# Tensor engine warm-up: dummy matmuls at the start of the attention projection blocks and of the second expert block

A Trainium2 kernel in raw Bass, reviewed for correctness before it was run.

## The reference

~~~python
import numpy as np
import jax
import jax.numpy as jnp
def _softmax(x, axis=-1):
    return jax.nn.softmax(x, axis=axis)
def _gelu(x):
    return jax.nn.gelu(x, approximate=True)
def _silu(x):
    return jax.nn.silu(x)
def _sigmoid(x):
    return jax.nn.sigmoid(x)
def _layernorm(x, axis=-1, eps=1e-05):
    m = jnp.mean(x, axis=axis, keepdims=True)
    v = jnp.var(x, axis=axis, keepdims=True)
    return (x - m) / jnp.sqrt(v + eps)
def _scatter_add(tgt, idx, src, axis=0):
    return tgt.at[idx].add(src)
def _segment_sum(src, seg, n):
    return jax.ops.segment_sum(src, seg, n)
kernel_name = 'mk_macaron_d1_jaxref_r4_a06285'
def setup_inputs(seed: int=0):
    np.random.seed(seed)
    _w = jnp.asarray
    def _L0_attn_setup():
        import jax, jax.numpy as jnp
        import numpy as np
        B, N, D, H = (2, 512, 256, 8)
        HD = D // H
        EPS = 1e-06
        def _interleave(a, b):
            return jnp.stack([a, b], axis=2).reshape(a.shape[0], 2 * a.shape[1], a.shape[2], a.shape[3])
        def _l2norm(x):
            return x / jnp.sqrt(jnp.sum(x * x, axis=-1, keepdims=True) + EPS)
        def _dense_rnn(x, Wq, Wk, Wv, Wf1, Wf2, Wbeta, Wog1, Wog2, norm_w, Wo):
            b, n, d = x.shape
            q = jax.nn.silu(x @ Wq)
            k = jax.nn.silu(x @ Wk)
            v = jax.nn.silu(x @ Wv)
            f = x @ Wf1 @ Wf2
            log_f = jax.nn.log_sigmoid(f)
            beta = jax.nn.sigmoid(x @ Wbeta) * 2.0
            shp = (b, n, H, HD)
            q, k, v, log_f = (t.reshape(shp) for t in (q, k, v, log_f))
            k = _l2norm(k)
            k_ = -beta[..., None] * k
            zero = jnp.zeros(shp, x.dtype)
            gk = _interleave(log_f, zero)
            a = _interleave(k_ * jnp.exp(log_f), k_)
            bb = _interleave(k, k)
            kk = _interleave(zero, k)
            vv = _interleave(zero, v)
            qq = _interleave(zero, q)
            seq = tuple((jnp.moveaxis(t, 1, 0) for t in (gk, a, bb, kk, vv, qq)))
            S0 = jnp.zeros((b, H, HD, HD), x.dtype)
            def step(S, inp):
                g, a_t, b_t, k_t, v_t, q_t = inp
                bS = jnp.einsum('bhk,bhkv->bhv', b_t, S)
                S = jnp.exp(g)[..., None] * S + a_t[..., None] * bS[:, :, None, :] + k_t[..., None] * v_t[:, :, None, :]
                o = jnp.einsum('bhk,bhkv->bhv', q_t, S)
                return (S, o)
            _, o = jax.lax.scan(step, S0, seq)
            o = jnp.moveaxis(o, 0, 1)[:, 1::2]
            out = o.reshape(b, n, d)
            gate = x @ Wog1 @ Wog2
            y = out * jax.nn.sigmoid(gate)
            yh = y.reshape(b, n, H, HD)
            yh = yh / jnp.sqrt(jnp.mean(yh * yh, axis=-1, keepdims=True) + EPS)
            y = yh.reshape(b, n, d) * norm_w
            return y @ Wo
        key = jax.random.key(seed)
        ks = jax.random.split(key, 11)
        std = 0.02
        w = lambda k, shape: jax.random.normal(k, shape, dtype=jnp.float32) * std
        return {'x': jax.random.normal(ks[0], (B, N, D), dtype=jnp.float32), 'Wq': w(ks[1], (D, D)), 'Wk': w(ks[2], (D, D)), 'Wv': w(ks[3], (D, D)), 'Wf1': w(ks[4], (D, HD)), 'Wf2': w(ks[5], (HD, D)), 'Wbeta': w(ks[6], (D, H)), 'Wog1': w(ks[7], (D, HD)), 'Wog2': w(ks[8], (HD, D)), 'norm_w': jnp.ones((D,), dtype=jnp.float32), 'Wo': w(ks[9], (D, D))}
    _L0_attn_in = _L0_attn_setup()
    def _L0_ffn_setup():
        import jax, jax.numpy as jnp
        import numpy as np
        TOPK = 2
        key = jax.random.key(seed)
        k0, k1, k2, k3 = jax.random.split(key, 4)
        B, S, H, I, E = (4, 512, 256, 512, 8)
        return {'hidden_states': jax.random.normal(k0, (B, S, H), dtype=jnp.float32), 'w1': jax.random.normal(k1, (E, 2 * I, H), dtype=jnp.float32) * 0.02, 'w2': jax.random.normal(k2, (E, H, I), dtype=jnp.float32) * 0.02, 'router_w': jax.random.normal(k3, (E, H), dtype=jnp.float32) * 0.02}
    _L0_ffn_in = _L0_ffn_setup()
    _d = {'L0_attn_x': _L0_attn_in['x'], 'L0_attn_Wq': _L0_attn_in['Wq'], 'L0_attn_Wk': _L0_attn_in['Wk'], 'L0_attn_Wv': _L0_attn_in['Wv'], 'L0_attn_Wf1': _L0_attn_in['Wf1'], 'L0_attn_Wf2': _L0_attn_in['Wf2'], 'L0_attn_Wbeta': _L0_attn_in['Wbeta'], 'L0_attn_Wog1': _L0_attn_in['Wog1'], 'L0_attn_Wog2': _L0_attn_in['Wog2'], 'L0_attn_norm_w': _L0_attn_in['norm_w'], 'L0_attn_Wo': _L0_attn_in['Wo'], 'L0_ffn_w1': _L0_ffn_in['w1'], 'L0_ffn_w2': _L0_ffn_in['w2'], 'L0_ffn_router_w': _L0_ffn_in['router_w']}
    _x0 = _d['L0_attn_x']
    _d['L0_attn_x'] = jax.random.normal(jax.random.fold_in(jax.random.key(seed), 1), (4, 1024, 256), dtype=_x0.dtype)
    del _x0
    return _d
def reference(L0_attn_x, L0_attn_Wq, L0_attn_Wk, L0_attn_Wv, L0_attn_Wf1, L0_attn_Wf2, L0_attn_Wbeta, L0_attn_Wog1, L0_attn_Wog2, L0_attn_norm_w, L0_attn_Wo, L0_ffn_w1, L0_ffn_w2, L0_ffn_router_w):
    def _L0_attn_ref(x, Wq, Wk, Wv, Wf1, Wf2, Wbeta, Wog1, Wog2, norm_w, Wo):
        import jax, jax.numpy as jnp
        import numpy as np
        B, N, D, H = (2, 512, 256, 8)
        HD = D // H
        EPS = 1e-06
        def _interleave(a, b):
            return jnp.stack([a, b], axis=2).reshape(a.shape[0], 2 * a.shape[1], a.shape[2], a.shape[3])
        def _l2norm(x):
            return x / jnp.sqrt(jnp.sum(x * x, axis=-1, keepdims=True) + EPS)
        def _dense_rnn(x, Wq, Wk, Wv, Wf1, Wf2, Wbeta, Wog1, Wog2, norm_w, Wo):
            b, n, d = x.shape
            q = jax.nn.silu(x @ Wq)
            k = jax.nn.silu(x @ Wk)
            v = jax.nn.silu(x @ Wv)
            f = x @ Wf1 @ Wf2
            log_f = jax.nn.log_sigmoid(f)
            beta = jax.nn.sigmoid(x @ Wbeta) * 2.0
            shp = (b, n, H, HD)
            q, k, v, log_f = (t.reshape(shp) for t in (q, k, v, log_f))
            k = _l2norm(k)
            k_ = -beta[..., None] * k
            zero = jnp.zeros(shp, x.dtype)
            gk = _interleave(log_f, zero)
            a = _interleave(k_ * jnp.exp(log_f), k_)
            bb = _interleave(k, k)
            kk = _interleave(zero, k)
            vv = _interleave(zero, v)
            qq = _interleave(zero, q)
            seq = tuple((jnp.moveaxis(t, 1, 0) for t in (gk, a, bb, kk, vv, qq)))
            S0 = jnp.zeros((b, H, HD, HD), x.dtype)
            def step(S, inp):
                g, a_t, b_t, k_t, v_t, q_t = inp
                bS = jnp.einsum('bhk,bhkv->bhv', b_t, S)
                S = jnp.exp(g)[..., None] * S + a_t[..., None] * bS[:, :, None, :] + k_t[..., None] * v_t[:, :, None, :]
                o = jnp.einsum('bhk,bhkv->bhv', q_t, S)
                return (S, o)
            _, o = jax.lax.scan(step, S0, seq)
            o = jnp.moveaxis(o, 0, 1)[:, 1::2]
            out = o.reshape(b, n, d)
            gate = x @ Wog1 @ Wog2
            y = out * jax.nn.sigmoid(gate)
            yh = y.reshape(b, n, H, HD)
            yh = yh / jnp.sqrt(jnp.mean(yh * yh, axis=-1, keepdims=True) + EPS)
            y = yh.reshape(b, n, d) * norm_w
            return y @ Wo
        return _dense_rnn(x, Wq, Wk, Wv, Wf1, Wf2, Wbeta, Wog1, Wog2, norm_w, Wo)
    def _L0_ffn_ref(hidden_states, w1, w2, router_w):
        import jax, jax.numpy as jnp
        import numpy as np
        TOPK = 2
        orig_shape = hidden_states.shape
        H = orig_shape[-1]
        E = w1.shape[0]
        I = w2.shape[-1]
        dtype = hidden_states.dtype
        x = hidden_states.reshape(-1, H)
        gating = x @ router_w.T
        probs = jax.nn.softmax(gating.astype(jnp.float32), axis=-1)
        topk_weights, selected_experts = jax.lax.top_k(probs, TOPK)
        topk_weights = topk_weights.astype(dtype)
        out = jnp.zeros_like(x)
        for e in range(E):
            ew = jnp.sum(topk_weights * (selected_experts == e), axis=-1, keepdims=True)
            h = x @ w1[e].T
            gate = jax.nn.silu(h[:, :I])
            y = h[:, I:] * gate @ w2[e].T
            out = out + y * ew
        return out.reshape(orig_shape)
    x = L0_attn_x
    x = x + 0.5 * _L0_ffn_ref(_layernorm(x, axis=-1), L0_ffn_w1, L0_ffn_w2, L0_ffn_router_w)
    x = x + _L0_attn_ref(_layernorm(x, axis=-1), L0_attn_Wq, L0_attn_Wk, L0_attn_Wv, L0_attn_Wf1, L0_attn_Wf2, L0_attn_Wbeta, L0_attn_Wog1, L0_attn_Wog2, L0_attn_norm_w, L0_attn_Wo)
    x = x + 0.5 * _L0_ffn_ref(_layernorm(x, axis=-1), L0_ffn_w1, L0_ffn_w2, L0_ffn_router_w)
    return x
_drawn_inputs = setup_inputs
def setup_inputs(seed=0):
    import zlib
    import numpy as np
    out = dict(_drawn_inputs(seed))
    spreads = {'L0_attn_norm_w': (1.0, 0.2)}
    factors = {'L0_attn_Wf1': 8.0,
     'L0_attn_Wf2': 8.0,
     'L0_attn_Wbeta': 23.453,
     'L0_attn_Wog1': 8.0,
     'L0_attn_Wog2': 8.0,
     'L0_ffn_w1': 8.0,
     'L0_ffn_w2': 8.0,
     'L0_ffn_router_w': 8.0}
    for name, (base, spread) in spreads.items():
        noise = np.random.default_rng([zlib.crc32(name.encode()), seed]).standard_normal(out[name].shape)
        drawn = base * np.exp(spread * noise) if base else spread * noise
        out[name] = jnp.asarray(drawn.astype(out[name].dtype))
    for name, factor in factors.items():
        out[name] = (out[name] * factor).astype(out[name].dtype)
    return out
~~~

## The kernel before

This version passed the check below.

Parts that the change does not touch are left out, as marked.

~~~python
import numpy as np
from contextlib import ExitStack
from dataclasses import dataclass
import concourse.bass as bass
from concourse import mybir
F32 = mybir.dt.float32
I32 = mybir.dt.int32
U32 = mybir.dt.uint32
ALU = mybir.AluOpType
ACT = mybir.ActivationFunctionType
AX = mybir.AxisListType
P = 128
BATCH, SEQ, DIM = 4, 1024, 256
TOKENS = BATCH * SEQ
KCH = DIM // P
EXPERTS, INNER, TOPK = 8, 512, 2
TILES = TOKENS // P
ICH = INNER // P
LN_EPS = 1e-5
SLOTS = TOKENS * TOPK // P + EXPERTS - 1
PAIRS = SLOTS // 2
assert SLOTS == 2 * PAIRS + 1
SPARE_TILES = EXPERTS - 1
AHEAD = 10
READY = 4
ROOM = TOKENS + P
XS_SPARE = EXPERTS * ROOM
XS_ROWS = XS_SPARE + SPARE_TILES * P
XW = DIM + 4
SUM_ROWS = TOKENS + P
GROUPS = 4
GT = TOKENS // P // GROUPS
LEAD, CHOSEN = 2, GROUPS - 1
HEADS, HD = 8, 32
HQ = P // HD
CHAINS = (HEADS // HQ) * BATCH
RANK = 32
EPS = 1e-6
CT = 16
SUB = 2 * CT
UN = 16
PT = CT * UN
PASSES = SEQ // PT
GS = CT + 1
LEVELS = (8, 4, 2, 1)
LW, RW = 16, 24
LOW, PAIR = 3, 2
FE = 12 * CT // 2
E_OFF = [0]
for _T in LEVELS[:LOW]:
    E_OFF.append(E_OFF[-1] + UN * (8 // _T) * (2 * _T + 1))
HS = 33 * SUB
FG = 2 * RANK + HEADS
# ... lines 54 to 91 left out
CONSTS = {"ident": P, "lower": P, "ones": P, "row": 64 + 2 * EXPERTS + TOKENS // P + SLOTS, "part": 1 + GT, "headsum": P, "headcol": HD}
SHARED = sum(w for n, w in CONSTS.items() if not n.startswith("head"))
# ... lines 94 to 116 left out
class Routing(Counting):
    def __init__(self, table, lasting, sb, sem, banks, rw, ident, rows, slot_u):
        super().__init__(lasting, sem("r_own"))
        self.rw, self.ident, self.lower = rw, ident, lasting["lower"]
# ... lines 121 to 166 left out
    def logits_vector(self, dve, g):
# ... lines 168 to 170 left out
        r.link(dve, dve.tensor_reduce(r.tmax[:, :], logits, AX.X, ALU.max))
        dve.tensor_tensor(r.prob[:, :, :], logits, r.tmax[:, :].unsqueeze(2).to_broadcast([P, GT, EXPERTS]), ALU.subtract).then_inc(r.s_sub, 1)
    def choose_vector(self, dve, g, meanwhile=None):
        r = self
# ... lines 175 to 317 left out
    def count_tensor(self, pe, g):
# ... lines 319 to 322 left out
        flat = r.both[:, :, :].rearrange("p i e -> p (i e)")
        pe.matmul(r.p_c[g][0], r.lower[:, :], flat, start=True, stop=True).then_inc(r.s_cnt, 1)
        pe.matmul(r.p_c[g][1], r.ones[:, :], flat, start=True, stop=True).then_inc(r.s_cnt, 1)
def scatter(pool, rows, slot_u, xs, s_scat, tiles=range(GT)):
    for i in tiles:
# ... lines 328 to 407 left out
def ffn_first(nc, tag, x_in, x1, a, xs, pool_sems):
    with ExitStack() as ctx:
        sems = []
        def sb(name, shape, dt=F32):
            return ctx.enter_context(nc.sbuf_tensor(f"{tag}_{name}", shape, dt))
        def sem(name):
            sems.append(ctx.enter_context(nc.semaphore(f"{tag}_{name}")))
            return sems[-1]
        psum = [ctx.enter_context(nc.psum_tensor(f"{tag}_bank{i}", [P, 512], F32)) for i in range(8)]
        consts, lasting = constants(sb, SHARED)
        ident, rw = lasting["ident"], sb("rw", [P, KCH, EXPERTS])
        wts = Weights(sb, sem)
        table = Table(sb, sem, LEAD)
        s_cst, s_init, s_copy = sem("cst"), sem("init"), sem("copy")
        s_x = [sem(f"x{g}") for g in range(GROUPS)]
        x = [sb(f"x{i}", [P, GT, DIM]) for i in range(GROUPS)]
# ... lines 424 to 426 left out
        p_c = [(psum[4][:, 0:GT * EXPERTS], psum[5][:, 0:GT * EXPERTS])] * CHOSEN + [late_counts(psum)]
        r = Routing(table, lasting, sb, sem, (psum[0:2], p_g, p_c), rw, ident, [sb(f"rows{i}", [P, GT, XW]) for i in range(GROUPS)],
                    [sb(f"slot_u{i}", [P, TOPK, GT], U32) for i in range(GROUPS)])
        def first_sync(sp):
# ... lines 431 to 440 left out
            sp.wait_ge(table.s_zero, 2)
            spare_rows(sp, empty, xs, s_init)
            wts.load(sp, a, range(READY))
            sp.wait_ge(s_copy, 16 * BATCH * LEAD)
# ... lines 445 to 489 left out
        first = Front(first_sync, next_sync, first_vector, first_scalar, first_tensor, first_gpsimd)
        late = Late(r, CHOSEN, x[CHOSEN], s_x[CHOSEN], s_cst, 16 * 2, s_init, SPARE_TILES, empty, 16 * TOPK * GT * LEAD,
                    [LEAD, CHOSEN], Slots(None, None, 0, 1, 6, 8, 9, 13))
        experts(nc, sb, sem, psum, a, ident, table, wts, xs, x1, pool_sems, first, late, ahead)
        clear(nc, sems)
def ffn_second(nc, tag, a, table, x2, out, xs, pool_sems):
    with ExitStack() as ctx:
        sems = []
        def sb(name, shape, dt=F32):
            return ctx.enter_context(nc.sbuf_tensor(f"{tag}_{name}", shape, dt))
        def sem(name):
            sems.append(ctx.enter_context(nc.semaphore(f"{tag}_{name}")))
            return sems[-1]
        psum = [ctx.enter_context(nc.psum_tensor(f"{tag}_bank{i}", [P, 512], F32)) for i in range(8)]
        consts, lasting = constants(sb, SHARED)
        ident, rw, s_copy = lasting["ident"], sb("rw", [P, KCH, EXPERTS]), sem("copy")
        s_cst, s_x, s_init = sem("cst"), sem("x"), sem("init")
        x, empty = sb("x", [P, GT, DIM]), sb("empty", [P, XW])
        table.room(sb, sem)
        r = Routing(table, lasting, sb, sem, (psum[0:2], [late_gate(psum)], [late_counts(psum)]), rw, ident,
                    [sb("rows", [P, GT, XW])], [sb("slot_u", [P, TOPK, GT], U32)])
        def first_sync(sp):
            wts.load(sp, a, range(1))
            sp.dma_start(consts[:, :], a["consts"][:, 0:SHARED]).then_inc(s_cst, 16)
            sp.dma_start(rw[:, :, :], a["rwt"]).then_inc(s_cst, 16)
        def next_sync(sp, load):
            sp.wait_ge(wts.s, 32)
            for m in range(2, AHEAD + 2):
                load(m, m % 2)
            for b in range(BATCH):
                sp.dma_start(x[:, 2 * b:2 * b + 2, :], token_rows(x2, b * SEQ + CHOSEN * PT, PT // P)).then_inc(s_x, 16)
            wts.load(sp, a, range(1, EXPERTS))
        def first_scalar(act):
            act.preload_act_table_set("silu_and_others")
        def first_tensor(pe):
            pe.wait_ge(s_cst, 16 * 2)
        def first_gpsimd(pool):
            pool.wait_ge(s_cst, 16 * 2)
            table.empty(pool, empty, lasting["part"][:, 0:1])
            pool.wait_ge(s_x, 16 * BATCH)
        def copy_out(sp):
            for g in range(GROUPS):
                rows = slice(g * TOKENS // GROUPS, (g + 1) * TOKENS // GROUPS)
                sp.dma_start(out[rows, :].rearrange("(p i) d -> p (i d)", p=P),
                             x2[rows, :].rearrange("(p i) d -> p (i d)", p=P)).then_inc(s_copy, 16)
            sp.wait_ge(s_copy, 16 * GROUPS)
        wts = Weights(sb, sem)
        first = Front(first_sync, next_sync, None, first_scalar, first_tensor, first_gpsimd)
        late = Late(r, 0, x, s_x, s_cst, 16 * 2, s_init, 0, empty, 16 * TOPK * GT * PASSES,
                    [0], Slots(2, 4, 6, 7, 12, 14, 15, 19))
        ahead = [sb(f"ahead{i}", [P, XW])[:, :] for i in range(AHEAD)]
        experts(nc, sb, sem, psum, a, ident, table, wts, xs, x2, pool_sems, first, late, ahead, copy_out)
        clear(nc, sems)
def late_gate(psum):
    return psum[7][:, 0:GT * EXPERTS]
def late_counts(psum):
    return psum[7][:, P:P + GT * EXPERTS], psum[7][:, 2 * P:2 * P + GT * EXPERTS]
@dataclass
class Front:
    sync: object
    next_sync: object
    vector: object
    scalar: object
    tensor: object
    gpsimd: object
@dataclass
class Late:
    r: object
    g: int
    x: object
    s_x: object
    s_cst: object
    constants: int
    s_init: object
    spares: int
    empty: object
    scattered: int
    groups: list
    slots: object
@dataclass
class Slots:
    stats: object
    moments: object
    rows: int
    turns: int
# ... lines 575 to 588 left out
def token_rows(t, first, count):
    return t[first:first + count * P, :].rearrange("(i p) d -> p i d", p=P)
def experts(nc, sb, sem, psum, a, ident, table, wts, xs, total, pool_sems, first_of, late, rows_ahead, finish=None):
    rows = [sb(f"tile{i}", [P, XW]) for i in range(2)]
    ahead = len(rows_ahead)
# ... lines 594 to 613 left out
    def tile(m, b):
        return rows_ahead[m] if early(m, ahead - 2) else rows[b][:, :]
    def arrived(eng, m, j, b):
        if early(m, ahead - 2):
            eng.wait_ge(s_ahead[m], 16)
        else:
            eng.wait_ge(s_in[b], 16 * j + (16 - 8 * ahead))
    def fetch(eng, copy, m, b, half):
# ... lines 622 to 624 left out
        copy(half_now[half][b][:, :, :], src.rearrange("p e k f -> p (e k) f")).then_inc(s_now[half], 1)
    with nc.Block(no_gpsimd_drain=True) as block:
        @block.sync
        def _(sp):
            def load(m, b):
# ... lines 630 to 632 left out
                t = sp.value_load(table.tile[0:1, bass.ds(m, 1)], min_val=0, max_val=XS_SPARE // P + SPARE_TILES - 1)
                sp.dma_start(tile(m, b), xs[bass.ds(t * P, P), :]).then_inc(s_ahead[m] if early(m, ahead - 2) else s_in[b], 16)
            first_of.sync(sp)
            sp.wait_ge(table.s_tab, 2)
# ... lines 637 to 644 left out
            for e in range(EXPERTS):
                load(full - EXPERTS + e, e % 2)
                table.tail_rows(sp, e, late.empty, xs, late.s_init)
            sp.wait_ge(late.s_init, 16 * (late.spares + EXPERTS))
            sp.wait_ge(pool_sems["late"], gathered)
            sp.wait_ge(table.s_tab, 4)
# ... lines 651 to 659 left out
        def _(pe):
            def turn_rows(m, j, b):
# ... lines 662 to 664 left out
                for k in range(KCH):
                    t = pe.transpose(p_x[:, k * P:(k + 1) * P], tile(m, b)[:, k * P:(k + 1) * P], ident[:, :])
                t.then_inc(s_xT, 1)
            def up(m, b, half):
                pe.wait_ge(s_now[half], m + 1)
                if half == 0:
                    pe.wait_ge(s_xTs, m + 1)
                    if not early(m):
                        pe.wait_ge(s_act, m - 1)
                bank = (p_g if half == 0 else p_u)[b]
                for i in range(ICH):
                    for k in range(KCH):
                        t = pe.matmul(bank[:, i * P:(i + 1) * P],
                                      half_now[half][b][:, k, i * P:(i + 1) * P],
                                      rowsT[b][:, k * P:(k + 1) * P], start=(k == 0), stop=(k == KCH - 1))
                t.then_inc(s_g if half == 0 else s_u, 1)
            def down(m, b, e):
                pe.wait_ge(s_act, m + 1)
# ... lines 683 to 725 left out
        def _(act):
# ... lines 727 to 759 left out
            with act.Fori(full // 2 - 1, PAIRS) as j:
                for b in range(2):
                    step(2 * j + b, b)
            step(SLOTS - 1, 0, last=True)
        @block.vector
        def _(dve):
# ... lines 766 to 783 left out
            def step(m, j, b, last=False):
# ... lines 785 to 789 left out
                if not (isinstance(m, int) and m == 0):
                    weigh(m - 1, j if b == 1 else j - 1, 1 - b)
                if not last:
                    meta(m + 1, j + (b == 1), 1 - b)
# ... lines 794 to 833 left out
            with dve.Fori((at.ranks + 5) // 2 + 1, PAIRS) as j:
                for b in range(2):
                    step(2 * j + b, j, b)
            step(SLOTS - 1, PAIRS, 0, last=True)
            weigh(SLOTS - 1, PAIRS, 0)
        @block.gpsimd
        def _(pool):
            def step(m, j, b):
                pool.wait_ge(s_ys, m + 1)
                if not (isinstance(m, int) and m == 0):
                    pool.wait_ge(s_out[1 - b], 16 * j if b == 0 else 16 * j + 16)
                pool.sem_inc(s_go, 1)
                pool.indirect_dma_start(total, bass.IndirectOffsetOnAxis(ap=place[b][:, 0:1], axis=0), yout[b][:, :], None,
# ... lines 847 to 854 left out
            last = (at.scatters + GT + 1) // 2
            for m in range(2 * last):
                for n in late.groups[:-1]:
                    route(m, n, 0)
                route(m, g, at.scatters)
                step(m, m // 2, m % 2)
            with pool.Fori(last, PAIRS) as j:
                for b in range(2):
                    step(2 * j + b, j, b)
            step(SLOTS - 1, PAIRS, 0)
            for b in range(2):
                pool.wait_ge(s_out[b], 16 * (PAIRS + 1 - b))
def attn_constants():
    c = {}
    p = np.arange(P)
    sel = np.zeros((HEADS, 2, P), np.float32)
    for g in range(2):
        sel[g * HQ + p // HD, g, p] = -1.0
    c["negsel"] = sel.reshape(HEADS, 2 * P)
    return c
@dataclass
class Setup:
    sync: object
    scalar: object
    vector: object
    vector_end: object
    s_const: object
    s_w: object
    loads: int
def attn(nc, x1, x2, xs, w, f_scr, table, pool_sems):
    cst = w
    with ExitStack() as ctx:
        def last(name, shape, dt=F32):
            return ctx.enter_context(nc.sbuf_tensor(f"at_{name}", shape, dt))
        kept = []
        psum = [ctx.enter_context(nc.psum_tensor(f"at_bank{i}", [P, 512], F32)) for i in range(2)]
        wide = ctx.enter_context(nc.psum_tensor("at_wide", [P, 1024], F32))
        psum += [wide[:, 0:512], wide[:, 512:1024]]
        psum += [ctx.enter_context(nc.psum_tensor(f"at_bank{i}", [P, 512], F32)) for i in range(4, 8)]
        wq, wk, wv, wo = (last(n, [P, KCH, DIM]) for n in ("wq", "wk", "wv", "wo"))
        nw, rw = last("nw", [P, KCH]), last("rw", [P, KCH, EXPERTS])
        wcat = last("wcat", [P, KCH, FG])
        wrank = last("wrank", [P, DIM])
        consts, lasting = constants(last, sum(CONSTS.values()))
        ident, headsum, headcol = (lasting[n] for n in ("ident", "headsum", "headcol"))
        epsk, eps4 = last("epsk", [P, 1]), last("eps4", [P, 1])
        mask = last("mask", [P, UN * GS])
        v, gt = (last(n, [P, CHAINS, PT]) for n in ("v", "gt"))
        kfk = last("kfk", [P, 1 + CHAINS, PT])
        kf, k = kfk[:, 0, :], kfk[:, 1:1 + CHAINS, :]
        qb = last("qb", [P, 2, CHAINS, PT])
        kb, q = qb[:, 0, :, :], qb[:, 1, :, :]
        eg, ek = last("eg", [P, CHAINS, UN * GS]), last("ek", [P, CHAINS, UN * GS])
        lf = ek
        fg = last("fg", [FG, BATCH * PT])
        kept_rows, kept_slots = last("kept_rows", [P, GT, XW]), last("kept_slots", [P, TOPK, GT], U32)
        xT = gt[:, :, :].rearrange("p (k c) t -> p k (c t)", k=KCH)
        S = last("S", [P, CHAINS, HD])
        ta = last("ta", [P, UN, CHAINS, SUB + CT])
        for n in ("w", "const", "init", "stat", "in0", "in1"):
            kept.append(ctx.enter_context(nc.semaphore(f"at_{n}")))
        s_w, s_const, s_init, s_stat, *s_x = kept
        begin = ctx.enter_context(ExitStack())
        first_rows = {n: begin.enter_context(nc.sbuf_tensor(f"begin_{n}", [P, BATCH * PT // P, DIM], F32)) for n in ("xa", "ya")}
        first_rows["stats"] = begin.enter_context(nc.sbuf_tensor("begin_stats", [P, BATCH * PT // P, 6], F32))
        loads = 16 * 10
        def setup_sync(sp):
            for b in range(BATCH):
                sp.dma_start(first_rows["xa"][:, 2 * b:2 * b + 2, :], token_rows(x1, b * SEQ, PT // P)).then_inc(s_x[b // 2], 16)
            sp.dma_start(consts[:, :], cst["consts"]).then_inc(s_const, 16)
            for dst, src in ((wcat, "wcat"), (wk, "wk"), (rw, "rwt")):
                sp.dma_start(dst[:, :, :], w[src]).then_inc(s_w, 16)
            sp.dma_start(nw[:, :], w["nw"]).then_inc(s_w, 16)
            sp.wait_ge(s_w, loads)
        def setup_scalar(act):
            act.dma_start(wrank[0:RANK, :], w["wf2"]).then_inc(s_w, 16)
            act.dma_start(wrank[RANK:2 * RANK, :], w["wog2"]).then_inc(s_w, 16)
            act.dma_start(wrank[2 * RANK:FG, :], cst["negsel"]).then_inc(s_w, 16)
            for h in range(2):
                act.wait_ge(s_x[h], 16 * BATCH // 2)
            for dst, src in ((wq, "wq"), (wv, "wv"), (wo, "wo")):
                act.dma_start(dst[:, :, :], w[src]).then_inc(s_w, 16)
            act.wait_ge(s_init, 1)
        def setup_vector(dve):
            dve.memset(epsk[:, :], EPS)
            dve.memset(eps4[:, :], 4 * EPS)
            dve.memset(mask[:, :], 1.0).then_inc(s_init, 1)
            dve.wait_ge(s_init, 1)
            dve.memset(mask[:, :].rearrange("p (u s) -> p u s", s=GS)[:, :, 0:1], 0.0)
            dve.memset(S[:, :, :], 0.0)
            xa, stats = first_rows["xa"], first_rows["stats"]
            for h in range(2):
                dve.wait_ge(s_x[h], 16 * BATCH // 2)
                for i in range(h * BATCH * PT // P // 2, (h + 1) * BATCH * PT // P // 2):
                    dve.bn_stats(stats[:, i, :], xa[:, i, :]).then_inc(s_stat, 1)
            dve.wait_ge(s_stat, BATCH * PT // P)
        def setup_vector_end(dve):
            dve.memset(kept_rows[:, :, :], 0.0)
            dve.wait_ge(s_const, 16)
            k0 = 64 + 2 * EXPERTS
            dve.tensor_scalar(kept_slots[:, :, :].rearrange("p c i -> p (c i)"), lasting["row"][:, k0:k0 + TOPK * GT],
                              lasting["part"][:, 0:1], float(XS_ROWS), ALU.add, ALU.add)
            dve.wait_ge(s_w, loads)
            for c in range(KCH):
                dve.tensor_scalar(wo[:, c, :], wo[:, c, :], nw[:, c:c + 1], None, ALU.mult)
            Routing.start(dve, table, lasting)
        setup = Setup(setup_sync, setup_scalar, setup_vector, setup_vector_end, s_const, s_w, loads)
        env = locals()
        def emission(tag):
            scope, sems = ExitStack(), []
            def sb(name, shape, dt=F32, at=scope):
                return at.enter_context(nc.sbuf_tensor(f"{tag}_{name}", shape, dt))
            def sem(name):
                sems.append(scope.enter_context(nc.semaphore(f"{tag}_{name}")))
                return sems[-1]
            return scope, sb, sem, sems
        def routing(sb, sem, banks):
            return Routing(table, lasting, sb, sem, banks, rw, ident, [kept_rows], [kept_slots])
        def fetched(sem):
            b = dict.fromkeys(("o", "xr", "xa", "ya", "stats"))
            b.update({n: sem(n) for n in ("pre", "nxt")})
            return b
        def rows(sb, b, a_sb, tm, begins):
            NT = BATCH * PT // P
            flat = a_sb[:, :, :].rearrange("p g c -> p (g c)")
            b["o"] = tm[:, 0:CHAINS * PT].rearrange("p (c t) -> p c t", c=CHAINS)
            b["xa"], b["xr"] = (flat[:, i * NT * DIM:(i + 1) * NT * DIM].rearrange("p (i d) -> p i d", i=NT) for i in range(2))
            if begins:
                b["stats"] = sb("stats", [P, NT, 6])
        def one(tag, s, nxt):
            scope, sb, sem, sems = emission(tag)
            with scope:
                b = fetched(sem)
                a_sb, tm = sb("a_sb", [P, CHAINS * UN, PAIR * RW]), sb("tm", [P, HQ * HS])
                rows(sb, b, a_sb, tm, nxt is not None)
                decays_and_triangles(nc, sb, sem, psum, s, nxt, env, b, a_sb, tm)
                with ExitStack() as z:
                    if nxt is not None:
                        b["ya"] = sb("ya", [P, BATCH * PT // P, DIM], at=z)
                    between(nc, sb, sem, psum, s, nxt, env, b, routing)
                clear(nc, sems)
        scope, sb, sem, sems = emission("begin")
        with scope:
            between(nc, sb, sem, psum, None, 0, env, {"o": None, "xr": None, **first_rows}, routing, setup)
            clear(nc, sems)
        begin.close()
# ... lines 1001 to 1004 left out
QUARTERS = [(g, c) for g in range(2) for c in range(2)]
BY_TIME = [(g, c) for c in range(2) for g in range(2)]
def both(t, g, c):
    return t[:, g * BATCH + 2 * c:g * BATCH + 2 * c + 2, :].rearrange("p c t -> p (c t)")
def between(nc, sb, sem, psum, prev, nxt, env, z, routing, setup=None):
    (x2, xs, wq, wk, wo, wcat, wrank, ident, headsum, epsk, eps4, k, q, kb, gt, xT, fg, lf, table, pool_sems) = (
        env[n] for n in ("x2 xs wq wk wo wcat wrank ident headsum epsk eps4 k q kb gt xT fg lf table pool_sems").split())
    o, xr, xa, ya, stats = (z[n] for n in ("o", "xr", "xa", "ya", "stats"))
    ends, begins = prev is not None, nxt is not None
    routes = ends and begins
    NT = BATCH * PT // P
    JOBS = [(t, w, g, c) for t, w in ((k, wk), (q, wq)) for g, c in QUARTERS]
    SQUARES = [psum[i] for i in (3, 2, 0, 1)]
    def rows(t, n, b, first=0):
        return t[bass.ds(first + b * SEQ + n * PT, PT), :].rearrange("(i p) d -> p i d", p=P)
    with ExitStack() as scope:
# ... lines 1021 to 1036 left out
        with nc.Block() as block:
            @block.sync
            def _(sp):
                stores = 0
                if setup is not None:
                    setup.sync(sp)
                if ends:
                    for b in range(BATCH):
                        sp.wait_ge(s_out, 2 * b + 2)
                        sp.dma_start(rows(x2, prev, b), xr[:, 2 * b:2 * b + 2, :]).then_inc(s_st, 16)
                        stores += 16
                if stores:
                    sp.wait_ge(s_st, stores)
            @block.gpsimd
            def _(pool):
                if ends:
                    for j, (g, c) in enumerate(BY_TIME):
                        pool.wait_ge(s_y, j + 1)
                        pool.tensor_tensor(sqy[j][:, :], both(o, g, c), both(o, g, c), ALU.mult).then_inc(s_sqy, 1)
                if begins:
                    for j, (g, c) in enumerate(QUARTERS):
                        pool.wait_ge(s_ev, j + 1)
                        pool.tensor_tensor(sqk[j][:, :], both(k, g, c), both(k, g, c), ALU.mult).then_inc(s_sq, 1)
            @block.tensor
            def _(pe):
                def job(j):
                    t, w, g, c = JOBS[j]
                    if j >= 3:
                        pe.wait_ge(s_ev, j - 2)
                    for kc in range(KCH):
                        i = pe.matmul(psum[j % 3][:, :], w[:, kc, g * P:(g + 1) * P], xT[:, kc, c * 512:(c + 1) * 512],
                                      start=(kc == 0), stop=(kc == KCH - 1))
                    i.then_inc(s_mm, 1)
                if setup is not None:
                    pe.wait_ge(setup.s_const, 16)
                for first in (0, 2):
                    for j in range(first, first + 2) if ends else ():
                        pe.wait_ge(s_sqy, j + 1)
                        pe.matmul(psum[4 + j][:, :], headsum[:, :], sqy[j][:, :], start=True, stop=True).then_inc(s_ssy, 1)
                    for i in range(2 * first, 2 * first + 4) if begins else ():
                        pe.wait_ge(s_xn, i + 1)
                        if i >= 2:
                            pe.wait_ge(s_xt, i - 1)
                        for c in range(KCH):
                            t = pe.transpose(psum[i % 2][:, c * P:(c + 1) * P], xn[:, i, c * P:(c + 1) * P], ident[:, :])
                        t.then_inc(s_tr, 1)
                if begins:
                    if setup is not None:
                        pe.wait_ge(setup.s_w, setup.loads)
                    for c in range(2):
                        pe.wait_ge(s_xt, NT // 2 * (c + 1))
                        for kc in range(KCH):
                            t = pe.matmul(psum[2 + c][0:FG, :], wcat[:, kc, :], xT[:, kc, c * 512:(c + 1) * 512],
                                          start=(kc == 0), stop=(kc == KCH - 1))
                        t.then_inc(s_fg, 1)
                if ends:
                    for i in range(NT):
                        b, half = i // 2, i % 2
                        if i % (NT // 2) == 0:
                            pe.wait_ge(s_yn, 2 + 2 * (i // (NT // 2)))
                        if i >= 2:
                            pe.wait_ge(s_out, i - 1)
                        for g in range(2):
                            t = pe.matmul(psum[i % 2][:, 0:DIM], o[:, g * BATCH + b, half * P:(half + 1) * P], wo[:, g, :], start=(g == 0), stop=(g == 1))
                        t.then_inc(s_wo, 1)
                if begins:
                    pe.wait_ge(s_fgc, 2)
                    for j, (g, c) in enumerate(QUARTERS):
                        if ends:
                            pe.wait_ge(s_ly, j + 1)
                        pe.matmul(psum[4 + j][:, :], wrank[0:RANK, g * P:(g + 1) * P], fg[0:RANK, c * 512:(c + 1) * 512],
                                  start=True, stop=True).then_inc(s_f, 1)
                if routes:
                    r.gate_tensor(pe, 0)
# ... lines 1111 to 1115 left out
                if begins:
                    for j in range(4, 8):
                        job(j)
                    for j in range(4):
                        pe.wait_ge(s_sq, j + 1)
                        pe.wait_ge(s_ev, min(j + 5, 8))
                        if j == 0 and ends:
                            pe.wait_ge(r.s_rows, 1)
                        pe.matmul(SQUARES[j][:, :], headsum[:, :], sqk[j][:, :], start=True, stop=True).then_inc(s_ss, 1)
                    pe.wait_ge(s_beta, 1)
                    for j, (g, c) in enumerate(QUARTERS):
                        pe.wait_ge(s_lf, j + 1)
                        pe.matmul(psum[4 + j][:, :], wrank[2 * RANK:FG, g * P:(g + 1) * P], fg[2 * RANK:FG, c * 512:(c + 1) * 512],
                                  start=True, stop=True).then_inc(s_bb, 1)
            @block.scalar
            def _(act):
# ... lines 1132 to 1138 left out
                act.preload_act_table_set("natural_log_exp_and_others")
                if setup is not None:
                    setup.scalar(act)
                if begins:
                    act.wait_ge(s_var, 1)
# ... lines 1144 to 1158 left out
                for first in (0, 2):
# ... lines 1160 to 1162 left out
                    if begins and ends:
                        act.wait_ge(s_y, first + 2)
                    for i in range(2 * first, 2 * first + 4) if begins else ():
                        turn(i)
                    if ends and first == 2 and begins:
# ... lines 1168 to 1181 left out
                if routes:
                    r.turn_scalar(act, 0, spare=lambda i: decayed(i) if i < 4 else log1p(i - 4))
                    r.choose_scalar(act, 0)
                elif begins:
# ... lines 1186 to 1275 left out
def decays_and_triangles(nc, sb, sem, psum, s, nxt, env, z, a_sb, tm):
    (k, kf, kfk, q, kb, qb, lf, eg, ek, mask, headcol, f_scr) = (
        env[n] for n in "k kf kfk q kb qb lf eg ek mask headcol f_scr".split())
    HALVES = CHAINS // 2
    with ExitStack() as outer:
# ... lines 1281 to 1290 left out
        with ExitStack() as scope:
# ... lines 1292 to 1304 left out
            HG = UN // 2 * GS
            gx = [psum[i][:, 0:UN * GS].rearrange("p (u s) -> p u s", s=GS) for i in range(2)]
            pmask = [psum[i][:, UN * GS:UN * GS + HG] for i in range(2)]
            E = env["wide"]
# ... lines 1309 to 1314 left out
            def level(t, l):
                T = LEVELS[l]
# ... lines 1317 to 1319 left out
            def pairs(l, half):
                T = LEVELS[l]
                e = E[:, E_OFF[l] + half * T:E_OFF[l] + half * T + 1]
                return bass.AP(tensor=e.tensor, offset=e.offset, ap=[list(e.ap[0]), [(2 * T + 1) * (8 // T), UN], [2 * T + 1, 8 // T], [1, T], [1, 2]])
            def after(l):
                T = LEVELS[l]
# ... lines 1326 to 1332 left out
            with nc.Block() as block:
                @block.vector
                def _(dve):
                    def decay(n):
                        b, c = n % 2, chain(n)
                        if n < 2:
                            dve.tensor_copy(pmask[b], mask[:, 0:HG]).then_inc(s_pm, 1)
                            dve.wait_ge(s_pm, n + 1)
                        else:
# ... lines 1342 to 1347 left out
                    def differences(n):
# ... lines 1349 to 1356 left out
                        dve.tensor_tensor(ek[:, c, :].rearrange("p (u s) -> p u s", s=GS),
                                          gs[b][:, :, CT:GS].to_broadcast([P, UN, GS]), gx[b], ALU.subtract).then_inc(s_d, 1)
                    def keys(n):
                        c = chain(n)
# ... lines 1361 to 1363 left out
                        for l in (1, 2, 0):
                            T = LEVELS[l]
# ... lines 1366 to 1392 left out
                def _(pool):
                    def two(t, c):
                        return t[:, c, :].rearrange("p (n r) -> p n r", r=2)
                    for n in range(CHAINS):
# ... lines 1397 to 1402 left out
                        NB = PT // 2
# ... lines 1404 to 1407 left out
                        pool.tensor_tensor(late[:, :, :], qb[:, :, c, :].rearrange("p a (n r) -> p a n r", r=2)[:, :, :, 1],
                                           f2[:, :, 1].unsqueeze(1).to_broadcast([P, 2, NB]), ALU.mult).then_inc(s_lt, 1)
                        if n >= 2:
                            pool.wait_ge(s_ts, n - 1)
# ... lines 1412 to 1423 left out
                def _(act):
# ... lines 1425 to 1440 left out
                    def exps(n):
# ... lines 1442 to 1445 left out
                        for l in (1, 2, 0):
                            T = LEVELS[l]
# ... lines 1448 to 1534 left out
def invert_and_scan(nc, scope, sb, sem, psum, s, nxt, env, z, a_sb, a_top, tk, s_tk, tm):
# ... lines 1536 to 1546 left out
    VALUES = [(t, g, c) for t in (v, gt) for g, c in QUARTERS]
    KEYS, GROUPS = 4 * LOW, 6 * LOW
    SIZES = (2, 4, 8, 16)
    SMALL = sum(2 * (2 * m - 1) for m in SIZES[:-1])
    TERMS = ((0, 1, 3, 5, 7, 9, 11, 15, 13), (0, 1, 2, 3, 5, 7, 9, 11, 15, 13))
    FORMED = ((1, 5, 8, 11, 14, 17, 20, 22, 23), (1, 2, 3, 7, 10, 13, 16, 19, 21, 22))
    REUSED = ({7: 1, 8: 2, 10: 3, 12: 4, 14: 5}, {7: 1, 8: 2, 9: 3, 10: 4, 12: 5, 14: 6})
    PARTS = len(TERMS[0])
# ... lines 1555 to 1573 left out
    def runs(n):
        level, gq = place(n)
        T = LEVELS[level]
# ... lines 1577 to 1665 left out
    with nc.Block() as block:
        @block.gpsimd
        def _(pool):
# ... lines 1669 to 1673 left out
            steps.open_gpsimd(pool, 1)
            pool.wait_ge(env["pool_sems"]["scat"], (s + 1) * (16 * TOPK * GT))
            steps.gpsimd(pool)
        @block.sync
# ... lines 1678 to 1681 left out
        def _(pe):
# ... lines 1683 to 1699 left out
            def total(p, y):
# ... lines 1701 to 1707 left out
                else:
                    H = CT // 2
# ... lines 1710 to 1723 left out
            def gate(j):
                t, g, c = VALUES[j]
                pe.wait_ge(s_vale, j - 3)
                pe.matmul(psum[j][:, :], wrank[RANK:2 * RANK, g * P:(g + 1) * P], fg[RANK:2 * RANK, c * 512:(c + 1) * 512],
                          start=True, stop=True).then_inc(s_val, 1)
            for n in range(KEYS):
                forth(n)
# ... lines 1731 to 1845 left out
def scan(sem, psum, s, env, z, nxt, home0, home1, home2, home3):
    k, q, kb, v, eg, ek, ta, S, ident = (env[n] for n in "k q kb v eg ek ta S ident".split())
    o, xa, stats, s_pre, s_nxt = (z[n] for n in ("o", "xa", "stats", "pre", "nxt"))
    NT = BATCH * PT // P
    HC = CHAINS // 2
    KQ = SUB + CT
    RO = KQ + SUB
# ... lines 1853 to 1858 left out
    ROWS = [(CHAINS, KQ), (CHAINS, SUB), (CHAINS, CT * 2)]
    HALF = (HC, SUB)
# ... lines 1861 to 1875 left out
    STAT = 6
    def sync(sp):
        if nxt is not None:
            for b in range(BATCH):
                sp.dma_start(xa[:, 2 * b:2 * b + 2, :], pass_rows(env["x1"], nxt, b)).then_inc(s_nxt, 16)
        for b in range(BATCH):
            sp.wait_ge(s_S[1], 2 * b + 5)
            sp.dma_start(z["xr"][:, 2 * b:2 * b + 2, :], pass_rows(env["x1"], s, b)).then_inc(s_pre, 16)
        sp.wait_ge(s_pre, 16 * BATCH)
    def stage(pool, u, b, first):
# ... lines 1886 to 1907 left out
    def tensor(pe):
        def step(u, b):
# ... lines 1910 to 1914 left out
            for f in range(2):
# ... lines 1916 to 1921 left out
                tiles(lambda c, r: pe.matmul(b_p[f][r, c, 0:KQ], S[r, ch + c, :], kq[b][r, ch + c, :],
                                             start=(c == 0), stop=False, skip_group_check=True)).then_inc(s_r[f], 1)
            for f in range(2):
                ch = HC * f
# ... lines 1926 to 1929 left out
                tiles(lambda c, r: pe.matmul(b_u[f][r, c * HD:(c + 1) * HD], tu[b][r, ch + c, :], R[f][r, c, :],
                                             start=True, stop=True)).then_inc(s_u[f], 1)
            for f in range(2):
                ch = HC * f
# ... lines 1934 to 1937 left out
                tiles(lambda c, r: pe.matmul(b_p[f][r, c, SUB:RO], U[f][r, c, :], ar[b][r, ch + c, :],
                                             start=False, stop=(c == HC - 1), skip_group_check=True)).then_inc(s_d[f], 1)
            spin(128)
        def spin(columns):
            pe.matmul(psum[7][:, 0:columns], ident[:, :], ident[:, 0:1].to_broadcast([P, columns]), start=True, stop=True)
        with pe.Fori(0, UN // 2) as j:
# ... lines 1944 to 1974 left out
    def vector(dve):
# ... lines 1976 to 1978 left out
        def step(u, b, last, row=None):
            for f in range(2):
# ... lines 1981 to 1988 left out
                dve.wait_ge(s_S[f], u + 1)
                dve.tensor_tensor(D[f][:, :, :], S[:, ch, :], eg[:, ch, bass.ds(u * GS + CT, 1)].to_broadcast([P, HC, HD]), ALU.mult).then_inc(s_dec[f], 1)
            if not last:
                turn(u + 1, 1 - b)
# ... lines 1993 to 2021 left out
def pool_dma_semaphores(nc, ctx, tag):
    return {n: ctx.enter_context(nc.semaphore(f"{tag}_{n}")) for n in ("scat", "late", "out0", "out1")}
def macaron(nc, a, x, out):
    def scratch(name, shape):
        return nc.dram_tensor(name, shape, F32, kind="Internal").ap()
    with ExitStack() as ctx:
# ... lines 2028 to 2031 left out
        def sb(name, shape, dt=F32):
            return ctx.enter_context(nc.sbuf_tensor(f"table_{name}", shape, dt))
        table = Table(sb, lambda n: ctx.enter_context(nc.semaphore(f"table_{n}")), CHOSEN)
# ... lines 2035 to 2050 left out
def kernel(**inputs):
# ... lines 2052 to 2055 left out
    for name, a in layouts({k: np.asarray(v) for k, v in inputs.items()}).items():
        a = np.ascontiguousarray(a)
        arrays[f"in_{name}_dram"] = a
        aps[name] = nc.dram_tensor(f"in_{name}_dram", a.shape, mybir.dt.from_np(a.dtype), kind="ExternalInput").ap()
    out = nc.dram_tensor("out_0_dram", (TOKENS, DIM), F32, kind="ExternalOutput").ap()
# ... lines 2061 to 2064 left out
~~~

## The change

The tensor engine is clock-gated when idle, so each phase begins with its matmuls at half rate. The change issues throwaway matmuls into PSUM bank 7 while the engine would otherwise be waiting for its first operands: seven in the setup block, four in each later projection block and two at the start of the second FFN. In the setup block the constants have not landed yet, so the dummies use the `mask` tile that the vector engine has just filled with ones, guarded by `s_init`. Nothing reads the dummy results, and the real matmuls overwrite the bank with `start=True`.

~~~diff
--- before.py
+++ after.py
@@ -522,8 +522,10 @@
         def first_scalar(act):
             act.preload_act_table_set("silu_and_others")
         def first_tensor(pe):
             pe.wait_ge(s_cst, 16 * 2)
+            for n in range(2):
+                pe.matmul(psum[7][:, :], ident[:, :], ident[:, 0:1].to_broadcast([P, 512]), start=True, stop=True)
         def first_gpsimd(pool):
             pool.wait_ge(s_cst, 16 * 2)
             table.empty(pool, empty, lasting["part"][:, 0:1])
             pool.wait_ge(s_x, 16 * BATCH)
@@ -878,8 +880,9 @@
     scalar: object
     vector: object
     vector_end: object
     s_const: object
+    s_init: object
     s_w: object
     loads: int
 def attn(nc, x1, x2, xs, w, f_scr, table, pool_sems):
     cst = w
@@ -957,9 +960,9 @@
             dve.wait_ge(s_w, loads)
             for c in range(KCH):
                 dve.tensor_scalar(wo[:, c, :], wo[:, c, :], nw[:, c:c + 1], None, ALU.mult)
             Routing.start(dve, table, lasting)
-        setup = Setup(setup_sync, setup_scalar, setup_vector, setup_vector_end, s_const, s_w, loads)
+        setup = Setup(setup_sync, setup_scalar, setup_vector, setup_vector_end, s_const, s_init, s_w, loads)
         env = locals()
         def emission(tag):
             scope, sems = ExitStack(), []
             def sb(name, shape, dt=F32, at=scope):
@@ -1066,10 +1069,18 @@
                     for kc in range(KCH):
                         i = pe.matmul(psum[j % 3][:, :], w[:, kc, g * P:(g + 1) * P], xT[:, kc, c * 512:(c + 1) * 512],
                                       start=(kc == 0), stop=(kc == KCH - 1))
                     i.then_inc(s_mm, 1)
+                def spin(a, b):
+                    pe.matmul(psum[7][:, :], a, b.to_broadcast([P, 512]), start=True, stop=True)
                 if setup is not None:
+                    pe.wait_ge(setup.s_init, 1)
+                    for n in range(7):
+                        spin(env["mask"][:, 1:1 + P], env["mask"][:, 1:2])
                     pe.wait_ge(setup.s_const, 16)
+                else:
+                    for n in range(4):
+                        spin(ident[:, :], ident[:, 0:1])
                 for first in (0, 2):
                     for j in range(first, first + 2) if ends else ():
                         pe.wait_ge(s_sqy, j + 1)
                         pe.matmul(psum[4 + j][:, :], headsum[:, :], sqy[j][:, :], start=True, stop=True).then_inc(s_ssy, 1)
~~~

## The check

The check is the build for the chip, then a run in the instruction-level simulator with its race detector on. The run must end, and the outputs must be finite and agree with the reference within bounds. The ways it can end:

A. it passes
B. a data race: two accesses to the same memory (SBUF, PSUM or DRAM) that nothing orders, a PSUM bank conflict among them
C. a semaphore race: a wait that different increments can meet, or an increment or clear that is not ordered with a wait and can change what the wait sees
D. deadlock or hang: instructions wait on each other for ever, whether the build finds the cycle, the simulator stops, or the run times out
E. NaN or inf turns up in an output or on the way
F. wrong values: finite, but they differ from the reference by more than the check allows
G. a read of memory that was never written or still holds another tile's data, or an access out of bounds
H. the build refuses the kernel: no space, an operand or instruction that the hardware rules do not allow, or a check of the builder such as low-precision accumulation
I. the chip stops the program with an error

## The review, before the run

The added work is three groups of dummy matmuls into `psum[7]`. Their values are never used, so what matters is ordering: the operands they read and the bank they write.

**Setup block, operand `mask` (least trusted place).** The tensor engine does `pe.wait_ge(setup.s_init, 1)` and then seven times `spin(env["mask"][:, 1:1 + P], env["mask"][:, 1:2])`. The producer is `setup_vector`:
- `dve.memset(mask[:, :], 1.0).then_inc(s_init, 1)`
- `dve.wait_ge(s_init, 1)`
- `dve.memset(mask[:, :].rearrange("p (u s) -> p u s", s=GS)[:, :, 0:1], 0.0)`

The only increment shown on `s_init` belongs to the first memset. The second memset has no `then_inc`, and it waits for the same value 1 that releases the tensor engine.

`GS = CT + 1 = 17` and `UN = 16`, so `mask` has 272 columns and the second memset writes columns 0, 17, 34, ..., 255. The stationary operand is columns 1 to 128. It misses column 0 but contains 17, 34, 51, 68, 85, 102 and 119: seven columns that the vector engine writes while the tensor engine may be reading them.

No edge orders the two in either direction. The vector engine does not wait for the spins, and the tensor engine does not wait for the second memset. Both are released by the same increment, and seven 512-column fp32 matmuls last far longer than a 16-element memset starts late, so they overlap in time as well. The moving operand, column 1 alone, is safe.

The next tensor wait, `setup.s_const`, comes after the spins. The old use of this semaphore, `act.wait_ge(s_init, 1)`, does not change this: it adds no edge between the second memset and the tensor engine. The arithmetic cannot be harmed, since bank 7 is overwritten. It is still an unordered SBUF read and write, which a race detector reports whatever the values.

**Later projection blocks.** The `else` branch spins on `ident`. It is part of `consts`, whose DMA the setup block waited for through `s_const`, and nothing shown rewrites it. Safe.

**Bank 7 in `between`.** Real writers are `psum[4 + j]` at j = 3: the `headsum` product, the `wrank` product and the beta product. All are tensor-engine matmuls issued after the spins, and matmuls complete in program order. Readers wait on `s_ssy`, `s_f`, `s_l` or `s_bb`, which the spins do not increment. Readers from the preceding phase are in an earlier Block. Safe.

**Bank 7 in `ffn_second`.** `late_gate` and `late_counts` use columns of bank 7, and the tensor engine fills them later. The two dummies come first, after `pe.wait_ge(s_cst, 16 * 2)`, which covers both DMAs that increment `s_cst`, so `ident` has landed. `first_vector` is `None`, so no first-phase vector hook touches the bank.

**Accumulation bits.** The Trainium skill's PSUM page says a matmul that starts a group clears the bits over the whole bank on the quadrants it writes. All spins precede any group in that bank in their block, so no open partial sum is lost.

**Shapes and build rules.** `[P, 128]` stationary and `[P, 1]` broadcast to 512 fp32 give exactly one 2 KiB bank. The existing scan `spin` already uses the same broadcast form. `mask` is in `env` because `env = locals()` follows its allocation. The `Setup` fields and the constructor call agree in order.

**Semaphore counts and deadlock.** No increments were added. `s_init` reaches 1 from a memset with no shown dependency on the tensor engine, so the new wait ends. No value is consumed or cleared within the block.

**Uninitialised reads and numerics.** The first memset fills all of `mask` before the wait passes, so the spins see ones or zeros and sums of at most 128. No NaN.

Chances: A 5%, B 89%, C 1%, D 1%, E 0.5%, F 1%, G 1%, H 1%, I 0.5%.

Forecast: B

## The result

The version failed with a data race.

~~~text
RaceCondition: Single-core race (core 0)
READ(at_mask) without proper synchronization with prior op WRITE(at_mask) which is DVE instruction #807, but this READ is only synchronized with DVE instructions through #806.
Prior Instruction I-4468 : DVE Memset wait:S[at_init]>=1 out=[dt.float32@at_mask_set:[[272, 128], [17, 16]]] mode=Const constant=0 
Current Instruction I-4274 :  PE Matmult wait:S[at_init]>=1 out=[dt.float32@at_bank7_set:[[512, 128], [1, 512]]] in=[dt.float32@at_mask_set+1:[[272, 128], [0, 512]], dt.float32@at_mask_set+1:[[272, 128], [1, 128]]] start_tensor_calc=True stop_tensor_calc=True tile_size=(128, 128) tile_position=(0, 0) 
~~~

## The repair

A later version passed the same check. Against the failing version:

~~~diff
--- before.py
+++ after.py
@@ -937,19 +937,19 @@
                 act.wait_ge(s_x[h], 16 * BATCH // 2)
             for dst, src in ((wq, "wq"), (wv, "wv"), (wo, "wo")):
                 act.dma_start(dst[:, :, :], w[src]).then_inc(s_w, 16)
             act.wait_ge(s_init, 1)
         def setup_vector(dve):
             dve.memset(epsk[:, :], EPS)
             dve.memset(eps4[:, :], 4 * EPS)
             dve.memset(mask[:, :], 1.0).then_inc(s_init, 1)
             dve.wait_ge(s_init, 1)
-            dve.memset(mask[:, :].rearrange("p (u s) -> p u s", s=GS)[:, :, 0:1], 0.0)
+            dve.memset(mask[:, :].rearrange("p (u s) -> p u s", s=GS)[:, :, 0:1], 0.0).then_inc(s_init, 1)
             dve.memset(S[:, :, :], 0.0)
             xa, stats = first_rows["xa"], first_rows["stats"]
             for h in range(2):
                 dve.wait_ge(s_x[h], 16 * BATCH // 2)
                 for i in range(h * BATCH * PT // P // 2, (h + 1) * BATCH * PT // P // 2):
                     dve.bn_stats(stats[:, i, :], xa[:, i, :]).then_inc(s_stat, 1)
             dve.wait_ge(s_stat, BATCH * PT // P)
         def setup_vector_end(dve):
             dve.memset(kept_rows[:, :, :], 0.0)
@@ -1067,19 +1067,19 @@
                     if j >= 3:
                         pe.wait_ge(s_ev, j - 2)
                     for kc in range(KCH):
                         i = pe.matmul(psum[j % 3][:, :], w[:, kc, g * P:(g + 1) * P], xT[:, kc, c * 512:(c + 1) * 512],
                                       start=(kc == 0), stop=(kc == KCH - 1))
                     i.then_inc(s_mm, 1)
                 def spin(a, b):
                     pe.matmul(psum[7][:, :], a, b.to_broadcast([P, 512]), start=True, stop=True)
                 if setup is not None:
-                    pe.wait_ge(setup.s_init, 1)
+                    pe.wait_ge(setup.s_init, 2)
                     for n in range(7):
                         spin(env["mask"][:, 1:1 + P], env["mask"][:, 1:2])
                     pe.wait_ge(setup.s_const, 16)
                 else:
                     for n in range(4):
                         spin(ident[:, :], ident[:, 0:1])
                 for first in (0, 2):
                     for j in range(first, first + 2) if ends else ():
                         pe.wait_ge(s_sqy, j + 1)
~~~

## Which parts matter

Each of these was run through the same check:

- only the part of the repair at lines 946 to 946 (from `dve.memset(mask[:, :].rearrange("p (u s) -> p u s", s=GS)[:, :, 0:1], `) of the failing version: failed with a data race, as before
- only the part of the repair at lines 1076 to 1076 (from `pe.wait_ge(setup.s_init, 1)`) of the failing version: deadlocked ("DeadlockException: Deadlock detected! / simulate(): machine quiescent with 55 timeline(s) still parked — deadlock: /   core 0 I-4264: parked on SemWait { wait: SyncWait { sync_type: semaphore, id: 179, ant_name: Some("begin_ev"), wait_mode: sem_ge_imm, wait_value: Some(1), wait_reg: None }, receive_overhead_ns: 35 }")

## Why

**The fault.** Two lines in `setup_vector` write `mask`, and only the first signals:
- `dve.memset(mask[:, :], 1.0).then_inc(s_init, 1)`
- `dve.wait_ge(s_init, 1)`
- `dve.memset(mask[:, :].rearrange("p (u s) -> p u s", s=GS)[:, :, 0:1], 0.0)`

The change adds a consumer of that signal on the tensor engine, `pe.wait_ge(setup.s_init, 1)`, followed by seven spins that read `env["mask"][:, 1:1 + P]`. The first memset raises `s_init` to 1. That one increment releases both the second memset and the spins, and no edge runs between those two.

**How the message follows.** The write is `[[272, 128], [17, 16]]`: 16 columns, 17 apart, starting at column 0. The stationary operand is `at_mask_set+1` with `[[272, 128], [1, 128]]`, columns 1 to 128. They share columns 17, 34, 51, 68, 85, 102 and 119. The moving operand repeats column 1 and shares none of them.

The tool counts the second memset as DVE instruction #807 and says that the read is synchronized only through #806. The memset prints its own `wait:S[at_init]>=1`, so #806 is, by inference, the first memset, the last vector instruction that value 1 vouches for.

**The repair.** It gives the second memset `.then_inc(s_init, 1)` and raises the tensor engine's wait to `pe.wait_ge(setup.s_init, 2)`. In the lines shown, `s_init` reaches 2 only when the second memset has completed. The second memset itself started after the first had completed, so the spins now follow both writes. This is a real ordering edge, so it cures the race rather than silencing the check. The waits at 1 in `setup_vector` and `setup_scalar` are met by the first increment as before.

**The two halves, each run alone.**
- With the increment only, the tensor engine still passes at 1, and the check failed with a data race as before.
- With the wait at 2 only, `s_init` never exceeds 1 in the lines shown, and the check deadlocked.

Both lines are therefore needed.

**Reading the deadlock.** The printed line names one of 55 parked timelines, a wait on `begin_ev` for 1. It is probably a downstream victim. In the tensor engine's stream the wait on `s_init` stands before the transposes and before every `job`. `s_ev` paces the reuse of the banks that the jobs fill and gates the squares formed from `k`. With the tensor engine held at `s_init`, no job runs. The tensor engine's own parked wait is not among the printed text, and the increments of `s_ev` are in lines left out, so this chain is inferred.

**What has nothing to do with it.** The four `ident` spins in the `else` branch, the two in `ffn_second` and the new `Setup` field are the same in the failing and the passing version. The choice of bank 7 is also unchanged.

**What is not settled.** The report does not say which of the two operands set it off. The column arithmetic points to the stationary one. A spin that reads only columns the second memset never touches, with the wait left at 1, was not run.

## On a chip

On a chip the fault would probably do no harm to the output: a spin would read ones or zeros from seven columns, both finite, and in the lines shown later matmuls with `start=True` overwrite `psum[7]` before anything reads it. This rests on the code, with some lines left out, and no chip run is shown. The access is still unsynchronised, which the Trainium skill's page "Trainium Architecture — The Big Picture" calls a real hazard in general, and it would matter if the product were used.

## The review in hindsight

The review was right. The step that decided it was to look past the first memset to the second, and to note that the second "has no `then_inc`, and it waits for the same value 1 that releases the tensor engine". It then checked that the regions really meet, listing the seven shared columns from `GS` = 17, which agree with the access patterns in the tool's message.

One claim went further than its support: "so they overlap in time as well". It compared the durations loosely and gave no start times. The tool names the memset as the prior instruction and objects to the missing synchronization, so overlap in time was neither needed nor shown.

## What to carry to other kernels

When a change adds a consumer to an existing semaphore, list every write to the consumed buffer and check that the awaited value covers each of them that the consumer must follow, not only the write that carries the increment. An initialisation in two steps, a fill and then a patch of some columns, needs, for a consumer that reads patched columns, an ordering that covers both writes, for example its signal on the patch, with the patch itself ordered after the fill, or a count that includes both. Raise the increment and the wait together: here the increment alone left the race and the wait alone deadlocked. A dummy operation whose result is thrown away still needs ordered operands to pass a race detector.
